# A change to a kernel

A Trainium2 kernel in Tile. Each change is traced through the code before it is run; then its result is given, and at the end why.

## The kernel

This version passes the check below.

~~~python
from contextlib import ExitStack
import concourse.bass as bass
import concourse.tile as tile
from concourse import mybir
from concourse.bass import ts
from concourse.masks import make_identity
from concourse._compat import with_exitstack
F32 = mybir.dt.float32
F32R = mybir.dt.float32r
AF = mybir.ActivationFunctionType
ALU = mybir.AluOpType
AX = mybir.AxisListType
PSUM = bass.MemoryType.PSUM
P = 128
LN_EPS = 1e-5
Q_EPS = 1e-6
CLAMP_LO = 1e-8
CLAMP_HI = 1.0 - 1e-8
@with_exitstack
def kernel_body(
    ctx: ExitStack,
    tc: tile.TileContext,
    x: bass.AP,
    gru_wT: bass.AP,
    gru_b: bass.AP,
    fus_wT: bass.AP,
    fus_b: bass.AP,
    gamma: bass.AP,
    beta: bass.AP,
    fc_wT: bass.AP,
    ffn_ln_w: bass.AP,
    ffn_ln_b: bass.AP,
    proj_wT: bass.AP,
    out: bass.AP,
):
    nc = tc.nc
    B, S, H = x.shape
    L = gru_wT.shape[0]
    F = fc_wT.shape[1]
    NC_ = H // P
    NT = S // P
    NF = F // P
    NQ = F // 512
    NP_ = NF // NC_
    const = ctx.enter_context(tc.tile_pool(name="const", bufs=1))
    small = ctx.enter_context(tc.tile_pool(name="small", bufs=8))
    wpool = ctx.enter_context(tc.tile_pool(name="wts", bufs=1))
    hp = ctx.enter_context(tc.tile_pool(name="h", bufs=6))
    dram = ctx.enter_context(tc.tile_pool(name="x1", bufs=1, space=bass.MemoryType.DRAM))
    rec = ExitStack()
    ctx.push(rec)
    fusp = rec.enter_context(tc.tile_pool(name="fus", bufs=1))
    tokp = rec.enter_context(tc.tile_pool(name="tok", bufs=11))
    xsp = rec.enter_context(tc.tile_pool(name="xs", bufs=9))
    stgp = rec.enter_context(tc.tile_pool(name="stg", bufs=4))
    x1 = [[dram.tile([P, H], F32, tag=f"x1_{b}_{t}", name=f"x1_{b}_{t}") for t in range(NT)] for b in range(B)]
    gw = [wpool.tile([P, NC_, H], F32, tag=f"w{l}", name=f"gw{l}") for l in range(L)]
    xs = {}
    def load_x(use, b, t):
        xs[use, b, t] = xsp.tile([P, H], F32, tag="xs", name=f"x{use}_{b}_{t}")
        nc.sync.dma_start(out=xs[use, b, t], in_=x[b, ts(t, P), :])
    def load_gw(l):
        nc.scalar.dma_start(out=gw[l], in_=gru_wT[l].rearrange("(c p) h -> p c h", p=P))
    gb = const.tile([P, L, NC_], F32, name="gb")
    gam = const.tile([P, NC_], F32, name="gam")
    bet = const.tile([P, NC_], F32, name="bet")
    fb = const.tile([P, H], F32, name="fb")
    lnw = const.tile([P, NF], F32, name="lnw")
    lnb = const.tile([P, NF], F32, name="lnb")
    for t in range(NT):
        load_x("n", 0, t)
    load_gw(0)
    nc.scalar.dma_start(out=gb, in_=gru_b)
    nc.scalar.dma_start(out=gam, in_=gamma)
    nc.scalar.dma_start(out=bet, in_=beta)
    for t in range(NT):
        load_x("n", 1, t)
    fw = fusp.tile([P, 2 * NC_, H], F32, name="fw")
    nc.scalar.dma_start(out=fb, in_=fus_b.broadcast_to([P, H]))
    nc.scalar.dma_start(out=fw, in_=fus_wT.rearrange("(c p) h -> p c h", p=P))
    for l in range(1, L):
        load_gw(l)
    nc.scalar.dma_start(out=lnw, in_=ffn_ln_w)
    nc.scalar.dma_start(out=lnb, in_=ffn_ln_b)
    ident = const.tile([P, P], F32, name="ident")
    make_identity(nc, ident)
    ones = const.tile([P, P], F32, name="ones")
    nc.vector.memset(ones, 1.0)
    mhalf = const.tile([P, 1], F32, name="mhalf")
    nc.vector.memset(mhalf, -0.5)
    ngb = const.tile([P, L, NC_], F32, name="ngb")
    def stats(parts, name, rs=None):
        st = small.tile([P, NQ, 6], F32, tag="st", name=f"st_{name}")
        for i, p in enumerate(parts):
            nc.vector.bn_stats(st[:, i, :], p)
        mv = small.tile([P, 2], F32, tag="mv", name=f"mv_{name}")
        nc.vector.bn_aggr(mv, st[:, : len(parts), :].rearrange("p n s -> p (n s)"))
        ve = small.tile([P, 1], F32, tag="ve", name=f"ve_{name}")
        nc.vector.tensor_scalar(ve, mv[:, 1:2], LN_EPS, None, ALU.add)
        if rs is None:
            rs = small.tile([P, 1], F32, tag="rs", name=f"rs_{name}")
        nc.gpsimd.tensor_tensor(rs, ve, mhalf, ALU.pow)
        return mv[:, 0:1], rs
    def normalise(dst, src, mu_rs):
        nc.vector.tensor_scalar(dst, src, mu_rs[0], mu_rs[1], ALU.subtract, ALU.mult)
    def ternary(dst, w, hi_lo):
        nc.vector.tensor_scalar(dst, w, hi_lo[1], None, ALU.is_lt)
        nc.vector.scalar_tensor_tensor(dst, w, hi_lo[0], dst.bitcast(F32), ALU.is_gt, ALU.subtract)
    def fc_part(i):
        return fc_wT[ts(i % NC_, P), ts(i // NC_, 512)]
    def proj_part(i):
        return proj_wT[ts(i, P), :]
    NW = NQ * NC_
    fcq, pwq = [], []
    with rec, tc.manual_schedule():
        zp = rec.enter_context(tc.tile_pool(name="z", bufs=14))
        gp = rec.enter_context(tc.tile_pool(name="gate", bufs=3))
        ps_u = rec.enter_context(tc.tile_pool(name="ps_u", bufs=3, space=PSUM))
        ps_t = rec.enter_context(tc.tile_pool(name="ps_t", bufs=3, space=PSUM))
        ps_f = rec.enter_context(tc.tile_pool(name="ps_f", bufs=2, space=PSUM))
        nc.vector.tensor_scalar(ngb, gb, -1.0, None, ALU.mult)
        now = [0]
        state = {}
        xT = {}
        rsv = {}
        turns, backs = [], []
        class Tokens(list):
            def append(self, tile_):
                super().append(tile_)
                self.at = now[0] + 2
        def ready(at):
            if isinstance(at, Tokens):
                return len(at) == NT and at.at <= now[0]
            return at <= now[0]
        def shares(cap_t, cap_b):
            mid, last = [], []
            for q, cap in ((turns, cap_t), (backs, cap_b)):
                for _ in range(cap):
                    if not q or not ready(q[0][0]):
                        break
                    m, e = q.pop(0)[1]()
                    if m is not None:
                        mid.append(m)
                    last.append(e)
            return mid, last
        def tokens(source, tok, rs, name):
            def go():
                src = source()
                mu, r = stats([src], name, rs)
                if tok is None:
                    return None, lambda: None
                nmr = small.tile([P, 1], F32, tag="nmr", name=f"nmr_{name}")
                def mid():
                    nc.vector.scalar_tensor_tensor(nmr, mu, -1.0, r, ALU.mult, ALU.mult)
                def last():
                    tile_ = tokp.tile([P, H], F32, tag="tok", name=f"tok_{name}")
                    nc.scalar.activation(tile_, src, AF.Identity, bias=nmr, scale=r)
                    tok.append(tile_)
                return mid, last
            return go
        def turned(zs, t, name):
            def source():
                pt = ps_t.tile([P, H], F32, tag="pt", name=f"pt_{name}")
                for c in range(NC_):
                    nc.tensor.transpose(pt[:, ts(c, P)], zs[c][:, ts(t, P)], ident)
                return pt
            return source
        def back(toks, dst, c, affine, name):
            def go():
                pf = ps_f.tile([P, S], F32, tag="pf", name=f"pf_{name}")
                for t in range(NT):
                    nc.tensor.transpose(pf[:, ts(t, P)], toks[t][:, ts(c, P)], ident)
                def last():
                    if affine:
                        nc.scalar.activation(
                            dst()[:, c, :], pf, AF.Identity,
                            bias=bet[:, c : c + 1], scale=gam[:, c : c + 1],
                        )
                    else:
                        nc.scalar.copy(dst()[:, c, :], pf)
                return None, last
            return go
        def norm(s, zs, tag):
            toks, at = Tokens(), now[0]
            def dst():
                if s not in state:
                    state[s] = hp.tile([P, NC_, S], F32, tag="h", name=f"h_{s[0]}{s[1]}")
                return state[s]
            for t in range(NT):
                turns.append([at + 1, tokens(turned(zs, t, f"{tag}_{t}"), toks, None, f"{tag}_{t}")])
            for c in range(NC_):
                backs.append([toks, back(toks, dst, c, True, f"{tag}_{c}")])
        def norm_last(s, tag):
            rsv[s] = small.tile([P, NT], F32, tag="rsv", name=f"rsv_{tag}")
            zs = [state[s][:, c, :] for c in range(NC_)]
            for t in range(NT):
                turns.append([now[0] + 1, tokens(turned(zs, t, f"{tag}_{t}"), None, rsv[s][:, t : t + 1], f"{tag}_{t}")])
        def norm_x(b, at, gap):
            toks = Tokens()
            def dst():
                if b not in xT:
                    xT[b] = hp.tile([P, NC_, S], F32, tag="h", name=f"xT_{b}")
                return xT[b]
            for t in range(NT):
                xturns.append([at + gap * t, tokens(lambda t=t: xs["n", b, t], toks, None, f"x{b}_{t}")])
            for c in range(NC_):
                xbacks.append([toks, back(toks, dst, c, False, f"x{b}_{c}")])
        xturns, xbacks = [], []
        def x_shares():
            mid, last = [], []
            for q in (xturns, xbacks):
                if q and ready(q[0][0]):
                    m, e = q.pop(0)[1]()
                    if m is not None:
                        mid.append(m)
                    last.append(e)
            return mid, last
        extra = []
        def slot(work=None, cap_t=1, cap_b=1):
            end = work() if work is not None else None
            mid, last = shares(cap_t, cap_b)
            m, e = x_shares()
            if end is not None:
                end(mid + m)
            else:
                for f in mid + m:
                    f()
            for f in last + e:
                f()
            if extra and extra[0][0] <= now[0]:
                extra.pop(0)[1]()
            now[0] += 1
        def gates(h, l, o, name, scans):
            def work():
                u = ps_u.tile([P, S], F32, tag="u", name=f"u_{name}")
                for c in range(NC_):
                    nc.tensor.matmul(
                        u, lhsT=gw[l][:, c, ts(o, P)], rhs=h[:, c, :],
                        start=(c == 0), stop=(c == NC_ - 1),
                    )
                z = zp.tile([P, S], F32, tag="z", name=f"z_{name}")
                t = gp.tile([P, S], F32, tag="t", name=f"t_{name}")
                a = gp.tile([P, S], F32, tag="a", name=f"a_{name}")
                nc.scalar.activation(a, u, AF.Sigmoid, bias=ngb[:, l, o : o + 1], scale=-1.0)
                nc.scalar.activation(z, u, AF.Sigmoid, bias=gb[:, l, o : o + 1])
                nc.scalar.activation(t, u, AF.Tanh, bias=gb[:, l, o : o + 1])
                def end(mid):
                    nc.vector.tensor_scalar(a, a, CLAMP_HI, CLAMP_LO, ALU.min, ALU.max)
                    nc.vector.tensor_tensor(z, z, t, ALU.mult)
                    for f in mid:
                        f()
                    scans(a, z)
                return end
            return work
        def scan(dst, a, z, backward):
            d = slice(None, None, -1) if backward else slice(None)
            nc.vector.tensor_tensor_scan(dst[:, d], a[:, d], z[:, d], 0.0, ALU.mult, ALU.add)
        def first_layer(b):
            zf, zb = [], []
            h = xT[b]
            for o in range(NC_):
                def scans(a, z, o=o):
                    f = zp.tile([P, S], F32, tag="z", name=f"zf_{b}_{o}")
                    scan(f, a, z, False)
                    scan(z, a, z, True)
                    zf.append(f)
                    zb.append(z)
                slot(gates(h, 0, o, f"{b}_0_{o}", scans))
            state[b, 0] = xT.pop(b)
            now[0] -= 1
            norm((b, 0), zf, f"{b}0_0")
            norm((b, 1), zb, f"{b}1_0")
            now[0] += 1
        def layer(s, l):
            zs = []
            h = state[s]
            for o in range(NC_):
                def scans(a, z, o=o):
                    scan(z, a, z, s[1] == 1)
                    zs.append(z)
                    if l < L - 1:
                        nc.vector.tensor_tensor(z, z, h[:, o, :], ALU.add)
                    elif o == NC_ - 1:
                        for c in range(NC_):
                            nc.vector.tensor_tensor(h[:, c, :], zs[c], h[:, c, :], ALU.add)
                slot(gates(h, l, o, f"{s[0]}{s[1]}_{l}_{o}", scans))
            now[0] -= 1
            if l < L - 1:
                norm(s, zs, f"{s[0]}{s[1]}_{l}")
            else:
                norm_last(s, f"{s[0]}{s[1]}_{l}")
            now[0] += 1
        def fusion(b):
            hs = [state.pop((b, 0)), state.pop((b, 1))]
            rs = [rsv.pop((b, 0)), rsv.pop((b, 1))]
            for t in range(NT):
                def work(t=t):
                    xt = xs["f", b, t]
                    nc.vector.tensor_tensor(xt, xt, fb, ALU.add)
                    pus = []
                    for d in range(2):
                        pu = ps_u.tile([P, H], F32, tag="u", name=f"pu_{b}_{t}_{d}")
                        for c in range(NC_):
                            nc.tensor.matmul(
                                pu, lhsT=hs[d][:, c, ts(t, P)], rhs=fw[:, d * NC_ + c, :],
                                start=(c == 0), stop=(c == NC_ - 1),
                            )
                        pus.append(pu)
                    def end(mid):
                        for f in mid:
                            f()
                        for d in range(2):
                            nc.vector.scalar_tensor_tensor(
                                xt, pus[d], rs[d][:, t : t + 1], xt, ALU.mult, ALU.add
                            )
                        nc.sync.dma_start(out=x1[b][t], in_=xt)
                    return end
                slot(work, 2, 2)
        def settle(*keys):
            while any(k not in state for k in keys) or turns or backs:
                slot(None, 2, 2)
        sums = {n: const.tile([P, NW], F32, name=f"sums_{n}") for n in ("fc", "pw")}
        limits = {}
        def staged(part, i, name):
            w = stgp.tile([P, 512], F32, tag="stg", name=f"{name}_{i}")
            nc.sync.dma_start(out=w, in_=part(i))
            return w
        def absolute(part, i, name):
            w = staged(part, i, f"{name}a")
            nc.scalar.activation(w, w, AF.Abs, accum_out=sums[name][:, i : i + 1])
        def threshold(name):
            tot = const.tile([P, 1], F32, name=f"tot_{name}")
            nc.vector.tensor_reduce(tot, sums[name], AX.X, ALU.add)
            pth = ps_u.tile([P, 512], F32, tag="u", name=f"pth_{name}")
            nc.tensor.matmul(pth[:, 0:1], lhsT=ones, rhs=tot, start=True, stop=True)
            absmean = const.tile([P, 1], F32, name=f"absmean_{name}")
            nc.vector.tensor_scalar(absmean, pth[:, 0:1], 1.0 / (H * F), Q_EPS, ALU.mult, ALU.add)
            hi = const.tile([P, 1], F32, name=f"hi_{name}")
            nc.vector.tensor_scalar(hi, absmean, 0.5, None, ALU.mult)
            lo = const.tile([P, 1], F32, name=f"lo_{name}")
            nc.vector.tensor_scalar(lo, absmean, -0.5, None, ALU.mult)
            limits[name] = (hi, lo)
        def quantised(made, part, i, name, new):
            if i % NC_ == 0:
                made.append(new(i // NC_))
            w = staged(part, i, f"{name}b")
            ternary(made[-1][:, i % NC_, :], w, limits[name])
        def new_fc(i):
            return wpool.tile([P, NC_, 512], F32R, tag=f"w{i}", name=f"fcq{i}")
        def new_pw(i):
            return hp.tile([P, NP_, 512], F32R, tag="h", name=f"pwq{i}")
        def fold_fusion():
            pb = ps_u.tile([P, H], F32, tag="u", name="pb")
            for k in range(2 * NC_):
                c = k % NC_
                nc.tensor.matmul(
                    pb, lhsT=bet[:, c : c + 1].broadcast_to([P, P]), rhs=fw[:, k, :],
                    start=(k == 0), stop=(k == 2 * NC_ - 1),
                )
            nc.vector.tensor_tensor(fb, pb, fb, ALU.add)
            for k in range(2 * NC_):
                c = k % NC_
                nc.vector.tensor_scalar(fw[:, k, :], fw[:, k, :], gam[:, c : c + 1], None, ALU.mult)
            for d in range(2):
                pm = ps_u.tile([P, H], F32, tag="u", name=f"pm_{d}")
                for c in range(NC_):
                    nc.tensor.matmul(
                        pm, lhsT=ones, rhs=fw[:, d * NC_ + c, :], start=(c == 0), stop=(c == NC_ - 1),
                    )
                for c in range(NC_):
                    w = fw[:, d * NC_ + c, :]
                    nc.vector.scalar_tensor_tensor(w, pm, -1.0 / H, w, ALU.mult, ALU.add)
        def load_pair(use, b):
            for t in range(NT):
                load_x(use, b, t)
        norm_x(0, 0, 0)
        norm_x(1, 0, 0)
        while len(xbacks) > NC_:
            slot()
        first_layer(0)
        while xbacks:
            slot()
        first_layer(1)
        fold_fusion()
        settle((0, 0), (0, 1), (1, 0), (1, 1))
        for b in range(0, B, 2):
            last_pair = b + 2 == B
            if b == 0:
                for name, part in (("fc", fc_part), ("pw", proj_part)):
                    for i in range(NW):
                        extra.append([0, lambda n=name, p=part, i=i: absolute(p, i, n)])
                    extra.append([0, lambda n=name: threshold(n)])
            if last_pair:
                at = now[0]
                for i in range(NW):
                    extra.append([at + 16 * (i // NC_), lambda i=i: quantised(fcq, fc_part, i, "fc", new_fc)])
                for i in range(2 * NC_):
                    extra.insert((i // NC_ + 1) * 2 * NC_ - NC_ + i % NC_, [at, lambda i=i: quantised(pwq, proj_part, i, "pw", new_pw)])
            for l in range(1, L):
                for s in ((b, 0), (b, 1), (b + 1, 0), (b + 1, 1)):
                    if l == L - 1 and not last_pair and s[1] == 0:
                        norm_x(s[0] + 2, now[0], 1)
                    if l == L - 2 and not last_pair and s[1] == 1:
                        load_pair("n", s[0] + 2)
                    layer(s, l)
            load_pair("f", b)
            if not last_pair:
                first_layer(b + 2)
            else:
                settle()
            load_pair("f", b + 1)
            fusion(b)
            if not last_pair:
                first_layer(b + 3)
            fusion(b + 1)
        while extra:
            extra.pop(0)[1]()
        for i in range(2 * NC_, NW):
            quantised(pwq, proj_part, i, "pw", new_pw)
    xpool = ctx.enter_context(tc.tile_pool(name="xres", bufs=3))
    pwp = ctx.enter_context(tc.tile_pool(name="rows", bufs=1))
    xres = {}
    tokp = ctx.enter_context(tc.tile_pool(name="ytok", bufs=4))
    ypool = ctx.enter_context(tc.tile_pool(name="y", bufs=2))
    gpool = ctx.enter_context(tc.tile_pool(name="g", bufs=2))
    accp = ctx.enter_context(tc.tile_pool(name="acc", bufs=1))
    ps_h = ctx.enter_context(tc.tile_pool(name="ps_h", bufs=2, space=PSUM))
    ps_x = ctx.enter_context(tc.tile_pool(name="ps_x", bufs=2, space=PSUM))
    ps_o = ctx.enter_context(tc.tile_pool(name="ps_o", bufs=1, space=PSUM))
    parts = []
    for v, name in ((lnw, "lnw"), (lnb, "lnb")):
        hi = const.tile([P, NF], F32R, name=f"{name}_hi")
        lo = const.tile([P, NF], F32R, name=f"{name}_lo")
        nc.vector.tensor_copy(hi, v)
        nc.vector.tensor_tensor(lo, v, hi.bitcast(F32), ALU.subtract)
        parts.append((hi, lo))
    def block_in(b):
        xres[b] = xpool.tile([P, NT, H], F32, tag="x1", name=f"xr{b}")
        for t in range(NT):
            nc.sync.dma_start(out=xres[b][:, t, :], in_=x1[b][t])
        srcs = [xres[b][:, t, :] for t in range(NT)]
        found = [stats([s], f"y{b}_{t}") for t, s in enumerate(srcs)]
        toks = []
        for t in range(NT):
            tok = tokp.tile([P, H], F32, tag="tok", name=f"ytok_{b}_{t}")
            normalise(tok, srcs[t], found[t])
            toks.append(tok)
        hi = ypool.tile([P, NC_, S], F32R, tag="yhi", name=f"yhi_{b}")
        lo = ypool.tile([P, NC_, S], F32R, tag="ylo", name=f"ylo_{b}")
        for c in range(NC_):
            px = ps_x.tile([P, S], F32, tag="px", name=f"py_{b}_{c}")
            for t in range(NT):
                nc.tensor.transpose(px[:, ts(t, P)], toks[t][:, ts(c, P)], ident)
            nc.scalar.copy(hi[:, c, :], px)
            nc.vector.tensor_tensor(lo[:, c, :], px, hi.bitcast(F32)[:, c, :], ALU.subtract)
        return hi, lo
    ys = {0: block_in(0), 1: block_in(1)}
    rows = []
    for (hi, lo), name in zip(parts, ("c1", "c2")):
        pc = ps_x.tile([P, H], F32, tag="px", name=f"p_{name}")
        for k in range(NF):
            for i, part in enumerate((hi, lo)):
                nc.tensor.matmul(
                    pc, lhsT=part[:, k : k + 1].broadcast_to([P, P]), rhs=pwq[k // NP_][:, k % NP_, :],
                    start=(k == 0 and i == 0), stop=(k == NF - 1 and i == 1),
                )
        row = pwp.tile([P, H], F32, tag=name, name=name)
        nc.scalar.copy(row, pc)
        rows.append(row)
    c1, c2 = rows
    def ffn(b):
        yhi, ylo = ys.pop(b)
        for t in range(NT):
            xt = xres[b][:, t, :]
            nc.gpsimd.tensor_tensor(xt, xt, c2, ALU.add)
        po = [ps_o.tile([P, H], F32, tag=f"po{t}", name=f"po_{b}_{t}") for t in range(NT)]
        acc = accp.tile([P, S], F32, tag="acc", name=f"acc_{b}")
        acc2 = accp.tile([P, S], F32, tag="acc2", name=f"acc2_{b}")
        def fc(k):
            ph = ps_h.tile([P, S], F32, tag="ph", name=f"ph_{b}_{k}")
            for c in range(NC_):
                w = fcq[k // NP_][:, c, ts(k % NP_, P)]
                nc.tensor.matmul(ph, lhsT=w, rhs=yhi[:, c, :], start=(c == 0), stop=False)
                nc.tensor.matmul(ph, lhsT=w, rhs=ylo[:, c, :], start=False, stop=(c == NC_ - 1))
            g = gpool.tile([P, S], F32, tag="g", name=f"g_{b}_{k}")
            nc.scalar.activation(g, ph, AF.Gelu)
            ghi = gpool.tile([P, S], F32R, tag="ghi", name=f"ghi_{b}_{k}")
            nc.scalar.activation(ghi, g, AF.Copy, scale=lnw[:, k : k + 1])
            sq = gpool.tile([P, S], F32, tag="sq", name=f"sq_{b}_{k}")
            nc.scalar.activation(sq, g, AF.Square)
            glo = gpool.tile([P, S], F32R, tag="glo", name=f"glo_{b}_{k}")
            nc.vector.scalar_tensor_tensor(
                glo, g, lnw[:, k : k + 1], ghi.bitcast(F32), ALU.mult, ALU.subtract
            )
            return g, sq, ghi, glo
        prev = None
        for k in range(NF + 1):
            cur = fc(k) if k < NF else None
            if prev is not None:
                g, sq, ghi, glo = prev
                kp = k - 1
                for t in range(NT):
                    for i, part in enumerate((ghi, glo)):
                        nc.tensor.matmul(
                            po[t], lhsT=part[:, ts(t, P)], rhs=pwq[kp // NP_][:, kp % NP_, :],
                            start=(kp == 0 and i == 0), stop=(kp == NF - 1 and i == 1),
                        )
                if kp == 0:
                    first = (g, sq)
                elif kp == 1:
                    nc.vector.tensor_tensor(acc, first[0], g, ALU.add)
                    nc.vector.tensor_tensor(acc2, first[1], sq, ALU.add)
                else:
                    nc.vector.tensor_tensor(acc, acc, g, ALU.add)
                    nc.vector.tensor_tensor(acc2, acc2, sq, ALU.add)
            prev = cur
        pst = ps_x.tile([P, 512], F32, tag="px", name=f"pst_{b}")
        for t in range(NT):
            for i, v in enumerate((acc, acc2)):
                nc.tensor.matmul(
                    pst[:, 2 * t + i : 2 * t + i + 1], lhsT=v[:, ts(t, P)], rhs=ones[:, 0:1],
                    start=True, stop=True,
                )
        sums = small.tile([P, NT, 2], F32, tag="sums", name=f"sums_{b}")
        nc.vector.tensor_scalar(
            sums, pst[:, 0 : 2 * NT].rearrange("p (t i) -> p t i", i=2), 1.0 / F, None, ALU.mult
        )
        nmu = small.tile([P, NT], F32, tag="nmu", name=f"nmu_{b}")
        nc.vector.tensor_scalar(nmu, sums[:, :, 0], -1.0, None, ALU.mult)
        var = small.tile([P, NT], F32, tag="var", name=f"var_{b}")
        nc.vector.tensor_tensor(var, nmu, sums[:, :, 0], ALU.mult)
        nc.vector.tensor_tensor(var, var, sums[:, :, 1], ALU.add)
        nc.vector.tensor_scalar(var, var, 0.0, LN_EPS, ALU.max, ALU.add)
        rsg = small.tile([P, NT], F32, tag="rsg", name=f"rsg_{b}")
        nc.gpsimd.tensor_tensor(rsg, var, mhalf.broadcast_to([P, NT]), ALU.pow)
        for t in range(NT):
            xt = xres[b][:, t, :]
            cen = gpool.tile([P, H], F32, tag="sq", name=f"cen_{b}_{t}")
            nc.vector.scalar_tensor_tensor(cen, c1, nmu[:, t : t + 1], po[t], ALU.mult, ALU.add)
            nc.vector.scalar_tensor_tensor(xt, cen, rsg[:, t : t + 1], xt, ALU.mult, ALU.add)
            nc.sync.dma_start(out=out[b, ts(t, P), :], in_=xt)
    for b in range(B):
        ffn(b)
        if b + 2 < B:
            ys[b + 2] = block_in(b + 2)
def kernel(**inputs):
    import numpy as _np
    import concourse.bacc as _bacc
    import concourse.tile as _tile
    from concourse.bass_utils import run_bass_kernel_spmd as _run
    L = 4
    def cols(v):
        return v.reshape(-1, P).T
    x = _np.asarray(inputs["x"])
    cond = _np.asarray(inputs["cond_1024"])[:L]
    laid = {
        "x": x,
        "gru_wT": _np.asarray(inputs["ctx_1024"])[:L].transpose(0, 2, 1),
        "gru_b": cond.reshape(L, -1, P).transpose(2, 0, 1),
        "fus_wT": _np.asarray(inputs["L0_xcond_fusion_W"]).T,
        "fus_b": _np.asarray(inputs["L0_xcond_fusion_b"]).reshape(1, -1),
        "gamma": cols(_np.asarray(inputs["L0_xcond_ln_gamma"])),
        "beta": cols(_np.asarray(inputs["L0_xcond_ln_beta"])),
        "fc_wT": _np.asarray(inputs["L0_ffn_W_fc"]).T,
        "ffn_ln_w": cols(_np.asarray(inputs["L0_ffn_ln_w"])),
        "ffn_ln_b": cols(_np.asarray(inputs["L0_ffn_ln_b"])),
        "proj_wT": _np.asarray(inputs["L0_ffn_W_proj"]).T,
    }
    nc = _bacc.Bacc("TRN2", target_bir_lowering=False, num_devices=1)
    arrays, args = {}, []
    for name, a in laid.items():
        a = _np.ascontiguousarray(a)
        arrays[f"in_{name}_dram"] = a
        args.append(
            nc.dram_tensor(f"in_{name}_dram", a.shape, mybir.dt.from_np(a.dtype), kind="ExternalInput").ap()
        )
    args.append(nc.dram_tensor("out_0_dram", x.shape, F32, kind="ExternalOutput").ap())
    with _tile.TileContext(nc) as tc:
        kernel_body(tc, *args)
    r = _run(nc, [arrays], core_ids=[0])
    return r.results[0]["out_0_dram"]
~~~

## The check

Each version is built for the chip and then run in the instruction-level simulator with its race detector on. The run must end, and the outputs must be finite and agree with the reference within bounds. A version can fail by a data race, a semaphore race, a deadlock, NaN or inf, wrong values, a read of memory that it has not written, or a refusal by the build. The simulator fills memory that was never written with NaN and refuses most reads of bytes that still belong to an earlier tile. Tile gives a tile its slot at its first write; tiles of one tag take their slots in the order in which the code first writes them, while other ready work may be reordered; a deadlock over slots is found when the kernel is built. The race detector takes semaphore waits and drains, with what follows from them, as order. Queue order serves between TensorE's matmuls and transposes, except in the row-tile case below; on another engine it does not order a compute instruction's write after an earlier compute instruction's read, whatever the distance. It also counts as data races, when nothing orders them, two engines on one PSUM bank and 32-partition quadrant, reads included; two matmuls from different row tiles of one tiling mode into one bank and quadrant; and two Pool instructions in which different Q7 cores both read or both write the same 16 partitions, the cores being counted from each operand's start partition. A wait on an engine's compute instruction covers its earlier compute instructions. Most reads of SBUF or PSUM bytes last written under another tensor's name are refused, padding included.

## Change 1, to the kernel above

~~~diff
--- before.py
+++ after.py
@@ -138,11 +138,22 @@
                 for _ in range(cap):
                     if not q or not ready(q[0][0]):
                         break
-                    m, e = q.pop(0)[1]()
-                    if m is not None:
-                        mid.append(m)
-                    last.append(e)
+                    take(q, mid, last)
             return mid, last
+        left = {}
+        def queue(q, key, at, go):
+            left[key] = left.get(key, 0) + 1
+            q.append((at, key, go))
+        def take(q, mid, last):
+            _, key, go = q.pop(0)
+            left[key] -= 1
+            m, e = go()
+            if m is not None:
+                mid.append(m)
+            last.append(e)
+        def need(*keys):
+            while any(left.get(k) for k in keys):
+                slot(None, 2, 2)
         def tokens(source, tok, rs, name):
             def go():
                 src = source()
@@ -187,14 +198,14 @@
                     state[s] = hp.tile([P, NC_, S], F32, tag="h", name=f"h_{s[0]}{s[1]}")
                 return state[s]
             for t in range(NT):
-                turns.append([at + 1, tokens(turned(zs, t, f"{tag}_{t}"), toks, None, f"{tag}_{t}")])
+                queue(turns, s, at + 1, tokens(turned(zs, t, f"{tag}_{t}"), toks, None, f"{tag}_{t}"))
             for c in range(NC_):
-                backs.append([toks, back(toks, dst, c, True, f"{tag}_{c}")])
+                queue(backs, s, toks, back(toks, dst, c, True, f"{tag}_{c}"))
         def norm_last(s, tag):
             rsv[s] = small.tile([P, NT], F32, tag="rsv", name=f"rsv_{tag}")
             zs = [state[s][:, c, :] for c in range(NC_)]
             for t in range(NT):
-                turns.append([now[0] + 1, tokens(turned(zs, t, f"{tag}_{t}"), None, rsv[s][:, t : t + 1], f"{tag}_{t}")])
+                queue(turns, s, now[0] + 1, tokens(turned(zs, t, f"{tag}_{t}"), None, rsv[s][:, t : t + 1], f"{tag}_{t}"))
         def norm_x(b, at, gap):
             toks = Tokens()
             def dst():
@@ -202,18 +213,15 @@
                     xT[b] = hp.tile([P, NC_, S], F32, tag="h", name=f"xT_{b}")
                 return xT[b]
             for t in range(NT):
-                xturns.append([at + gap * t, tokens(lambda t=t: xs["n", b, t], toks, None, f"x{b}_{t}")])
+                queue(xturns, b, at + gap * t, tokens(lambda t=t: xs["n", b, t], toks, None, f"x{b}_{t}"))
             for c in range(NC_):
-                xbacks.append([toks, back(toks, dst, c, False, f"x{b}_{c}")])
+                queue(xbacks, b, toks, back(toks, dst, c, False, f"x{b}_{c}"))
         xturns, xbacks = [], []
         def x_shares():
             mid, last = [], []
             for q in (xturns, xbacks):
                 if q and ready(q[0][0]):
-                    m, e = q.pop(0)[1]()
-                    if m is not None:
-                        mid.append(m)
-                    last.append(e)
+                    take(q, mid, last)
             return mid, last
         extra = []
         def slot(work=None, cap_t=1, cap_b=1):
@@ -227,8 +235,8 @@
                     f()
             for f in last + e:
                 f()
-            if extra and extra[0][0] <= now[0]:
-                extra.pop(0)[1]()
+            if extra:
+                extra.pop(0)()
             now[0] += 1
         def gates(h, l, o, name, scans):
             def work():
@@ -256,6 +264,7 @@
             d = slice(None, None, -1) if backward else slice(None)
             nc.vector.tensor_tensor_scan(dst[:, d], a[:, d], z[:, d], 0.0, ALU.mult, ALU.add)
         def first_layer(b):
+            need(b)
             zf, zb = [], []
             h = xT[b]
             for o in range(NC_):
@@ -272,6 +281,7 @@
             norm((b, 1), zb, f"{b}1_0")
             now[0] += 1
         def layer(s, l):
+            need(s)
             zs = []
             h = state[s]
             for o in range(NC_):
@@ -291,6 +301,7 @@
                 norm_last(s, f"{s[0]}{s[1]}_{l}")
             now[0] += 1
         def fusion(b):
+            need((b, 0), (b, 1))
             hs = [state.pop((b, 0)), state.pop((b, 1))]
             rs = [rsv.pop((b, 0)), rsv.pop((b, 1))]
             for t in range(NT):
@@ -316,9 +327,6 @@
                         nc.sync.dma_start(out=x1[b][t], in_=xt)
                     return end
                 slot(work, 2, 2)
-        def settle(*keys):
-            while any(k not in state for k in keys) or turns or backs:
-                slot(None, 2, 2)
         sums = {n: const.tile([P, NW], F32, name=f"sums_{n}") for n in ("fc", "pw")}
         limits = {}
         def staged(part, i, name):
@@ -373,48 +381,45 @@
         def load_pair(use, b):
             for t in range(NT):
                 load_x(use, b, t)
+        def freed(l):
+            for i in range(l * NC_, (l + 1) * NC_):
+                extra.append(lambda i=i: quantised(fcq, fc_part, i, "fc", new_fc))
+            if l < 2:
+                for i in range(l * NC_, (l + 1) * NC_):
+                    extra.append(lambda i=i: quantised(pwq, proj_part, i, "pw", new_pw))
         norm_x(0, 0, 0)
         norm_x(1, 0, 0)
-        while len(xbacks) > NC_:
-            slot()
         first_layer(0)
-        while xbacks:
-            slot()
         first_layer(1)
         fold_fusion()
-        settle((0, 0), (0, 1), (1, 0), (1, 1))
         for b in range(0, B, 2):
             last_pair = b + 2 == B
             if b == 0:
                 for name, part in (("fc", fc_part), ("pw", proj_part)):
                     for i in range(NW):
-                        extra.append([0, lambda n=name, p=part, i=i: absolute(p, i, n)])
-                    extra.append([0, lambda n=name: threshold(n)])
-            if last_pair:
-                at = now[0]
-                for i in range(NW):
-                    extra.append([at + 16 * (i // NC_), lambda i=i: quantised(fcq, fc_part, i, "fc", new_fc)])
-                for i in range(2 * NC_):
-                    extra.insert((i // NC_ + 1) * 2 * NC_ - NC_ + i % NC_, [at, lambda i=i: quantised(pwq, proj_part, i, "pw", new_pw)])
+                        extra.append(lambda n=name, p=part, i=i: absolute(p, i, n))
+                    extra.append(lambda n=name: threshold(n))
             for l in range(1, L):
+                if last_pair:
+                    freed(l - 1)
                 for s in ((b, 0), (b, 1), (b + 1, 0), (b + 1, 1)):
                     if l == L - 1 and not last_pair and s[1] == 0:
                         norm_x(s[0] + 2, now[0], 1)
                     if l == L - 2 and not last_pair and s[1] == 1:
                         load_pair("n", s[0] + 2)
                     layer(s, l)
+            if last_pair:
+                freed(L - 1)
             load_pair("f", b)
             if not last_pair:
                 first_layer(b + 2)
-            else:
-                settle()
             load_pair("f", b + 1)
             fusion(b)
             if not last_pair:
                 first_layer(b + 3)
             fusion(b + 1)
         while extra:
-            extra.pop(0)[1]()
+            extra.pop(0)()
         for i in range(2 * NC_, NW):
             quantised(pwq, proj_part, i, "pw", new_pw)
     xpool = ctx.enter_context(tc.tile_pool(name="xres", bufs=3))
~~~

### Trace

1. The diff, in order.
- `shares` hands its pop to `take`; `queue`, `left` and `need` count pending turns and backs per key.
- `norm`, `norm_last`, `norm_x` and `x_shares` queue through these (tags pt, tok, pf, h, rsv).
- `slot` pops one `extra` per slot, with no time test.
- `first_layer`, `layer` and `fusion` begin with `need`; `settle` and the two start loops go.
- `freed(l)` queues the fcq and pwq entries per layer (tags w0..w3, h, stg).

The shapes are not printed. The constants (`16 * (i // NC_)`, xs bufs 9, z bufs 14, four `po` banks beside two `ph` and two `px`) fit H = S = 512, NC_ = NT = 4, F = 2048, NW = 16. L is 4. `if not last_pair` is live for B of 4 or more.

2. Does `freed` overwrite weights still wanted? In the last pair, `freed(l - 1)` comes before the layers of l, after every `gates` on gw[l-1]. gw[0] is last read by `first_layer(b + 3)`, in the pair before. `freed(3)` follows the last layer. `extra` is FIFO, so absolute and threshold precede any quantised entry that reads `limits`. The indices run 0..15 for fc, 0..7 for pw, then 8..15 after the drain; `made[-1]` is the right tile each time. This closes.

3. Are there enough h slots for pwq0 and pwq1? The last pair holds four states (`state[b, 0] = xT.pop(b)` reuses xT), and bufs is 6. pwq2 and pwq3 come after both fusions. This closes.

4. Can `need` spin? Both queues are FIFO, `now` grows each slot, and a back's turns are queued in the same order as the backs. Each loop ends. Data order is kept too: `need(s)` runs before `h = state[s]`, and `fusion` needs both its rsv tiles.

5. The removed `settle` drained every queue before the layers began. Start-up under the new code, slot by slot:
- 0..3: x0 turns; 4..7: x1 turns; 5..8: x0 backs. `need(0)` ends at 9.
- 9..12: `first_layer(0)`, with the x1 backs. now = 13.
- 13..16: `first_layer(1)`, turns of (0,0). Its toks have at = 18.
- 17..19: `need((0,0))`, cap 2: turns (0,1)_0..3 and (1,0)_0..1; backs of (0,0) at 18 and 19. It exits at 20 with (1,0)_2.._3 and four (1,1) turns still queued.

6. Steady state, numbering the layer calls k = 0..11, with call k in slots 20+4k to 23+4k and caps of 1. Slots 20..25 use up the six left-over turns. Call 0 queues its turns for slot 24, but they run at 26..29. Each call adds four turns and removes four, so the lag of two slots persists. Backs of (0,1), (1,0) and (1,1) take slots 20..23, 24..27 and 28..31. Therefore call k, for k = 0..7, has turns at 26+4k..29+4k, and backs at 32+4k..35+4k. Call k+4 starts at 36+4k, so `need` adds no slot.

7. Do 11 tok buffers (`bufs=11`) hold? At call 8 (l = 3, s = (0,0)), `norm_x(2, now[0], 1)` runs with now = 52. Its toks are written at 52..55, at = 57, and its backs run 57..60. Call 5: backs 52..55. Call 6: turns 50..53, backs 56..59. Call 7: turns 54..57, backs 60..63. Live counts:
- Before 52: 4 + 2 = 6; after 53: 10.
- 54: turn tok is the 11th, x tok the 12th. A slot frees at the c3 transposes of call 5, in slot 55.
- 55: four freed, two added, 10. 56: 11.
- 57: tok of call 7, t = 3, would be the 12th. Holders: call 6 has four, call 7 three, x has four.

8. Is writing ahead of a release in the text fatal in itself? In both versions, z in slot 16 is the 15th of 14: its activation stands before the transposes of (0,0)_3 that release four zf tiles. PE can go on to those alone, so that shape is survivable. Slot 54 is the same: the PE work of 55 needs a u bank from 52, a pt from 52 and a pf from 53, all read by ScalarE before the stuck write. That one closes.

9. The same test for slot 57. The release must be c3 of call 6 (slot 59) or c3 of x (slot 60). Slot 57 issues two backs, call 6 c1 and x c0, and each writes a `pf`; ps_f has bufs 2, so both are taken. Their reads are `nc.scalar.activation(dst()...)` and `nc.scalar.copy`, issued by `for f in last + e`, where the tok activation comes first. The Trainium skill states that ScalarE's queue is strict FIFO. With its written order kept under `manual_schedule`, ScalarE stands at the tok write; the two pf banks are not read; PE cannot write the pf of slot 58, and so never reaches slot 59 or 60. The cycle is tok → PE transposes → pf → ScalarE → tok.

10. Against the old count: after `settle` there was no lag, so with layers from T, call 6's backs ran T+33..36 and call 7's turns T+32..35. The peak was also 12, at T+35, by the x tok. That slot had one pf, whose ScalarE read (in `last`) came before the x tok (in `e`). PE could reach T+36 and release. The 11 buffers sufficed there by one slot of lookahead, which the two-slot lag removes.

11. Other places, briefly. z under the lag: two calls of four plus two, at most 10 of 14. xs loads are placed as before. `extra` at one per slot uses stg in order. fw and fb are folded before any fusion, as before. No new operand kind or engine appears.

12. Weighing: the tok/pf cycle at slot 57 follows if there are at least two pairs and ScalarE's work keeps its written order under `manual_schedule`; neither is printed outright. The remaining hunks keep data order. The forecast is a deadlock over slots, found at the build.

Verdict before the run: it deadlocks (chance of passing: 17 in 100).

### Result

The version deadlocked.

~~~text
DeadlockException: Deadlock detected!
Tile xf_1_1_2841 (needed by I-2842, InstDMACopy from kernel.py::61) is waiting for a slot of tag 'xs' of pool 'xs' (bufs=9); all of that tag's slots are held by xf_0_0_2713, xf_0_1_2715, xf_0_2_2717, xf_0_3_2719, xf_1_0_2839, xn_3_0_1859, xn_3_1_1861, xn_3_2_1863, xn_3_3_1865.
Tile tok_11_2_3_2312 (needed by I-2313, InstActivation from kernel.py::168) is waiting for a slot of tag 'tok' of pool 'tok' (bufs=11); all of that tag's slots are held by tok_10_2_0_1984, tok_10_2_1_2032, tok_10_2_2_2079, tok_10_2_3_2128, tok_11_2_0_2177, tok_11_2_1_2230, tok_11_2_2_2270, tok_x2_0_2082, tok_x2_1_2131, tok_x2_2_2180, tok_x2_3_2233.
Tile pf_10_2_2_2340 (needed by I-2341, InstMatmult from kernel.py::183) is waiting for a slot of tag 'pf' of pool 'ps_f' (bufs=2); all of that tag's slots are held by pf_10_2_1_2298, pf_x2_0_2303.
If the tiles on a line above must be live at the same time, raise bufs= for their tag or give some of them another tag.
  line 583, in kernel: with _tile.TileContext(nc) as tc:
~~~

## Trying a fix

Step 9 found it. In slot 57, `tok_11_2_3` is the 12th live tile against `bufs=11`: four `tok_10_2`, three `tok_11_2` and four `tok_x2` hold the slots. `pf_10_2_1` and `pf_x2_0` hold both `pf` banks, so `pf_10_2_2` waits. The `xs` wait is downstream.

~~~diff
--- before.py
+++ after.py
@@ -51,6 +51,6 @@
     ctx.push(rec)
     fusp = rec.enter_context(tc.tile_pool(name="fus", bufs=1))
-    tokp = rec.enter_context(tc.tile_pool(name="tok", bufs=11))
-    xsp = rec.enter_context(tc.tile_pool(name="xs", bufs=9))
+    tokp = rec.enter_context(tc.tile_pool(name="tok", bufs=12))
+    xsp = rec.enter_context(tc.tile_pool(name="xs", bufs=8))
     stgp = rec.enter_context(tc.tile_pool(name="stg", bufs=4))
     x1 = [[dram.tile([P, H], F32, tag=f"x1_{b}_{t}", name=f"x1_{b}_{t}") for t in range(NT)] for b in range(B)]
~~~

Recounted slot by slot, `tok` peaks at 12 in slots 54 and 57, so twelve slots remove every wait on a later release; pairs without the lag also peak at 12 or lower. `xs` never holds more than two groups of four in text order, so eight suffice and the SBUF total stays unchanged. The remaining risk is a count elsewhere, such as `z` in slot 16, or a race in the later code that the deadlock hid. Chance of passing: 85 in 100.

The patched version passed the check.

The pass confirms that twelve `tok` buffers cure the deadlock and that `z` works with 14; the patched version was not run on a chip. All of the change stays. The patch gives up the spare ninth `xs` buffer, and with it a load's room to run ahead; neither number was run alone. The 15th `z` in slot 16 still waits for a release that stands later in the code, but PE reaches that release without it, as step 8 traced.

## Why change 1 failed

The rule is that a tile written ahead of its release in the code is safe only if the releasing engine can get there without the blocked write or anything queued behind it; it follows from the slot cycle in the message and the engine order in the code. `settle` protected these lines: with the queues emptied, the twelfth write came after its slot's `pf` read, with the releasing transposes next.

On a chip. The build stops while the instructions are being ordered, so no program exists and nothing reaches a chip.

The trace in hindsight. Steps 7, 9 and 10 hold and decided it. The result settles the doubt of step 12: a second pair exists, and the cycle shows that ScalarE's order was kept. Step 1's shapes were inferred, since the input sizes are left out; the four tokens per call fit NT = 4. The trace did not foresee the `xs` line, likely a consequence, since the `xn_3` tiles wait to be consumed. Step 8's `z` overrun proved survivable: the patched version passes with that pool still at 14.

To carry over. When a drain before a software pipeline is replaced by waits on single keys, rerun the slots with the backlog that remains. Count the live tiles of each shared tag. Where the count passes `bufs`, check that the release needs nothing queued behind the blocked write, such as the read that frees a PSUM bank.
